# Two attention layers, second over a paged cache, with gated low-rank feed-forward

A Trainium2 kernel in raw Bass, and a series of changes to it. Each change is traced through the code, then its result is given.

Phase 1 runs causal attention for eight batch items: each slot interleaves item b's eight score groups with the projection of item b + 1 and the dense output of item b - 1. The tensor engine fills fixed PSUM banks, the scalar and vector engines empty them, gpsimd applies the rotary products and the sync engine issues DMAs. The tables for phase 2 (`cw`, `sw` and the masks) are made during phase 1. Phase 2 walks 8 groups by 8 items over a paged cache with operands split into high and low parts, and sums its output products in `hacc`; phase 3 applies the feed-forward. Counting semaphores between the five instruction streams order the accesses that cross streams; many thresholds are a multiple of the item number.

## The inputs

The reference program's inputs, by name, type and shape:

~~~text
x: float32 [8, 128, 512]
itok_B_1_7: int32 [8]
itok_Bx16_0_63: int32 [8, 16]
itok_B_207_1644: int32 [8]
L0_cond_weight: float32 [512, 512]
L0_cond_bias: float32 [512]
L0_cond_lora_a_weights: float32 [8, 16, 512]
L0_cond_lora_b_weights: float32 [8, 512, 16]
L0_cond_scaling_factors: float32 [8]
L0_attn_w_qkv: float32 [768, 512]
L0_attn_b_qkv: float32 [768]
L0_attn_w_dense: float32 [512, 512]
L0_attn_b_dense: float32 [512]
L0_cond2_Wq: float32 [4096, 512]
L0_cond2_Wk: float32 [1024, 512]
L0_cond2_Wv: float32 [1024, 512]
L0_cond2_Wo: float32 [512, 4096]
L0_cond2_q_norm_w: float32 [128]
L0_cond2_k_norm_w: float32 [128]
L0_cond2_k_cache: float32 [64, 32, 8, 128]
L0_cond2_v_cache: float32 [64, 32, 8, 128]
L0_ffn_W: float32 [512, 512]
L0_ffn_b: float32 [512]
L0_ffn_A: float32 [64, 512]
L0_ffn_B: float32 [512, 64]
L0_ffn_gate_w: float32 [4, 512]
L0_ffn_gate_b: float32 [4]
~~~

## The kernel

This version passes the check below. Parts that the changes do not touch are left out, as marked.

~~~python
from contextlib import ExitStack
import numpy as np
import concourse.bass as bass
from concourse import mybir
ALU = mybir.AluOpType
ACT = mybir.ActivationFunctionType
AX = mybir.AxisListType
F32 = mybir.dt.float32
F32R = mybir.dt.float32r
BF16 = mybir.dt.bfloat16
I32 = mybir.dt.int32
P = 128
B, S, D = 8, 128, 512
KT = D // P
H1, G1, D1 = 32, 8, 16
R1 = 16
C1 = 8
QKV1 = (H1 + 2 * G1) * D1
G, REP, HD = 8, 4, 128
PAGES, PSIZE, NPP = 64, 32, 16
L = PSIZE * NPP
LT = L // P
NT = LT + 1
QKV2 = (REP + 2) * HD
SCALE2 = 1.0 / float(np.sqrt(HD))
EPS = 1e-6
MASKED = -1e30
TWO_PI = (6.28125, 0.0019350051879882812, 3.019916050e-07)
RANKS = (8, 16, 32, 64)
MAXR, NR = 64, 4
W3 = D + NR + MAXR
def wait(eng, sem, value):
    if isinstance(value, int) and value <= 0:
        return
    eng.wait_ge(sem, value)
def hold(eng):
    eng.nop(nofuse=True)
def wide(ap, n):
    return ap.unsqueeze(2).broadcast_to([ap.shape[0], ap.shape[1], n])
def over(ap, n):
    return ap.unsqueeze(1).broadcast_to([ap.shape[0], n, ap.shape[1]])
def phase1(nc, t, x1t_h, x1t_l, ident, consts, raw, raw_in, x1_dram, kv_dram):
    with ExitStack() as ctx:
        sb = lambda n, s, d=F32: ctx.enter_context(nc.sbuf_tensor("a_" + n, s, d))
        sem = lambda n: ctx.enter_context(nc.semaphore("a_" + n))
        ps = ctx.enter_context(nc.psum_tensor("a_ps", [P, 8, 512], F32))
        SC, PT, CTX, M0, M1, M2 = (0, 1), (2, 3), 4, 5, 6, 7
        NQK = H1 + G1
# ... lines 49 to 104 left out
        def has_next(b):
            return not (isinstance(b, int) and b == B - 1)
        def has_last(b):
            return not (isinstance(b, int) and b == 0)
# ... lines 109 to 125 left out
            def load_in(b):
                wait(sp, xb_sb, b)
                sp.dma_start(xin[:], t["x"][bass.ds(b, 1)].rearrange("b s d -> (b s) d")).then_inc(xin_in, 16)
            def store(b):
                sp.wait_ge(x1_sb, b + 1)
                sp.dma_start(x1_dram[bass.ds(b, 1)].rearrange("b s d -> (b s) d"), x1[:]).then_inc(x1_out, 16)
# ... lines 132 to 143 left out
            def slot(b):
                if has_next(b):
                    load(b + 1)
                load_in(b)
                gather(b)
                if has_last(b):
                    store(b - 1)
# ... lines 151 to 155 left out
        def _(pe):
# ... lines 157 to 213 left out
            def turn_context(d):
                pe.wait_ge(cx_sb, d + 1)
                wait(pe, bd_sb, KT * (d + 2 if has_next(d) else d + 1))
                for k in range(KT):
                    mm = pe.transpose(ps[:, M2, k * P:(k + 1) * P], cx[:, k * P:(k + 1) * P], ident[:])
                mm.then_inc(cxt_ps, 1)
            def dense(d):
                pe.wait_ge(cxt_sb, d + 1)
                if has_next(d + 1) and has_next(d):
                    pe.wait_ge(low_sb, d + 3)
                wait(pe, xl_sb, d)
# ... lines 225 to 232 left out
            def slot(b):
                nxt, last = has_next(b), has_last(b)
                scores(b, 0)
                if last:
                    context(b - 1, 7)
                if nxt:
                    low_rank(b + 1)
                scores(b, 1)
                if nxt:
                    cond(b + 1)
                if last:
                    turn_context(b - 1)
                turn_probs(b, 0)
                scores(b, 2)
                turn_probs(b, 1)
                scores(b, 3)
                if last:
                    dense(b - 1)
                context(b, 0)
                turn_probs(b, 2)
                context(b, 1)
                scores(b, 4)
                if nxt:
                    project(b + 1)
                turn_probs(b, 3)
                context(b, 2)
                scores(b, 5)
                turn_probs(b, 4)
                context(b, 3)
                if last:
                    turn_x1(b - 1)
                scores(b, 6)
                turn_probs(b, 5)
                context(b, 4)
                scores(b, 7)
                if nxt:
                    turn(b + 1)
                turn_probs(b, 6)
                context(b, 5)
                context(b, 6)
                turn_probs(b, 7)
# ... lines 274 to 286 left out
        def _(act):
            def low_out(a):
                act.wait_ge(low_ps, a + 1)
                wait(act, yt_ps, a)
                act.activation(low[:], ps[0:R1, M0, 0:P], ACT.Copy, scale=ls[:, 0:1]).then_inc(low_sb, 1)
# ... lines 292 to 297 left out
            def qt_out(a):
                act.wait_ge(qt_ps, a + 1)
                wait(act, sc_ps, 8 * a)
                act.activation(qt[:].rearrange("p k s -> p (k s)"), ps[:, M1, :], ACT.Copy).then_inc(qt_sb, 1)
            def exponent(b, c):
                act.wait_ge(bias_sb, 8 * b + c + 1)
                wait(act, pt_ps, 8 * b + c - 1)
                for j in range(4):
                    h = 4 * c + j
                    op = act.activation(pr[:, c % 2, j], sm[:, c % 2, j], ACT.Exp, bias=nb[:, h:h + 1],
                                        scale=1.0 / D1, accum_out=rs[:, h:h + 1])
                op.then_inc(exp_done, 1)
            def probs_out(b, c):
                act.wait_ge(pt_ps, 8 * b + c + 1)
                wait(act, pv_done, 8 * b + c - 1)
                act.activation(pt[:, c % 2].rearrange("p j s -> p (j s)"), ps[:, PT[c % 2], :], ACT.Copy).then_inc(pt_sb[1], 1)
            def context_out(d):
                act.wait_ge(cxt_ps, d + 1)
                wait(act, de_ps, d)
                act.activation(cxt[:].rearrange("p k s -> p (k s)"), ps[:, M2, :], ACT.Copy).then_inc(cxt_sb, 1)
            def x1_high(d):
                act.wait_ge(xt_ps, d + 1)
                act.activation(x1t_h[:, bass.ds(d, 1)].rearrange("p b k s -> p (b k s)"), ps[:, M0, :], ACT.Copy).then_inc(xh_sb, 1)
            def slot(b):
                nxt, last = has_next(b), has_last(b)
                exponent(b, 0)
                if nxt:
                    low_out(b + 1)
                exponent(b, 1)
                if nxt:
                    y_out(b + 1)
                if last:
                    context_out(b - 1)
                exponent(b, 2)
                probs_out(b, 1)
                exponent(b, 3)
                exponent(b, 4)
                probs_out(b, 3)
                exponent(b, 5)
                if last:
                    x1_high(b - 1)
                exponent(b, 6)
                probs_out(b, 5)
                if nxt:
                    qt_out(b + 1)
                exponent(b, 7)
                probs_out(b, 7)
            load_tables(act)
            low_out(0)
            act.wait_ge(cond_in, 16 * len(cond_weights))
            y_out(0)
            table_sines(act)
            qt_out(0)
# ... lines 351 to 354 left out
        def _(dve):
            def qkv_out(a):
                dve.wait_ge(q_ps, a + 1)
                wait(dve, rope_ab, a)
                wait(dve, v_sb, a)
                dve.tensor_tensor(qkv[:, 0:D], ps[:, M2, :], b_qkv[:, 0:D], ALU.add)
                dve.wait_ge(kv_ps, a + 1)
                dve.tensor_tensor(qkv[:, D:], ps[:, M1, 0:QKV1 - D], b_qkv[:, D:], ALU.add).then_inc(qkv_sb, 1)
            def rope_sum(a):
                dve.wait_ge(rope_ab, a + 1)
                wait(dve, kt_ps, a)
                dve.tensor_tensor(qr[:], rope_a[:, 0:H1].rearrange("p h d -> p (h d)"),
                                  rope_b[:, 0:H1].rearrange("p h d -> p (h d)"), ALU.add)
                shape = [P, G1, 4, D1]
                dve.tensor_tensor(kr[:], rope_a[:, H1:].unsqueeze(2).broadcast_to(shape),
                                  rope_b[:, H1:].unsqueeze(2).broadcast_to(shape), ALU.add).then_inc(rope_done, 1)
            def keys_out(a, parts):
                dve.wait_ge(kt_ps, a + 1)
                wait(dve, sc_ps, 8 * a)
                for k in parts:
                    dve.tensor_tensor(bd[:, k], over(ps[:, M2, k * P:(k + 1) * P], 8), wide(blocks[:], P), ALU.mult).then_inc(bd_sb, 1)
            def mask(b, c):
                dve.wait_ge(sc_ps, 8 * b + c + 1)
                wait(dve, exp_done, 8 * b + c - 1)
                hold(dve)
                for j in range(4):
                    h = 4 * c + j
                    op = dve.tensor_tensor_reduce(sm[:, c % 2, j], ps[:, SC[c % 2], j * P:(j + 1) * P], causal[:], 1.0, MASKED,
                                                  ALU.add, ALU.max, mx[:, h:h + 1])
                op.then_inc(masked, 1)
                dve.wait_ge(masked, 8 * b + c + 1)
                dve.tensor_scalar(nb[:, 4 * c:4 * c + 4], mx[:, 4 * c:4 * c + 4], -1.0 / D1, None, ALU.mult).then_inc(bias_sb, 1)
            def probs_out(b, c):
                dve.wait_ge(pt_ps, 8 * b + c + 1)
                wait(dve, pv_done, 8 * b + c - 1)
                dve.tensor_copy(pt[:, c % 2].rearrange("p j s -> p (j s)"), ps[:, PT[c % 2], :]).then_inc(pt_sb[0], 1)
            def invert(b):
                dve.wait_ge(exp_done, 8 * (b + 1))
                wait(dve, cx_sb, b)
                dve.reciprocal(ri[:], rs[:]).then_inc(ri_sb, 1)
# ... lines 395 to 399 left out
                                  wide(ri[:], D1), ALU.mult).then_inc(cx_sb, 1)
            def residual(d):
                dve.wait_ge(de_ps, d + 1)
                dve.wait_ge(xb_sb, d + 1)
                wait(dve, xt_ps, d)
                wait(dve, x1_out, 16 * d)
                dve.tensor_tensor(x1[:], ps[:, M0, :], xb[:], ALU.add).then_inc(x1_sb, 1)
            def x1_rest(d):
                dve.wait_ge(xh_sb, d + 1)
                dve.tensor_tensor(x1t_l[:, bass.ds(d, 1)].rearrange("p b k s -> p (b k s)"), ps[:, M0, :],
                                  x1t_h[:, bass.ds(d, 1)].rearrange("p b k s -> p (b k s)"), ALU.subtract).then_inc(xl_sb, 1)
            def slot(b):
                nxt, last = has_next(b), has_last(b)
                mask(b, 0)
                if last:
                    normalize(b - 1)
                mask(b, 1)
                probs_out(b, 0)
                mask(b, 2)
                mask(b, 3)
                if last:
                    residual(b - 1)
                probs_out(b, 2)
                mask(b, 4)
                if not last:
                    table_products(dve)
                if nxt:
                    qkv_out(b + 1)
                mask(b, 5)
                probs_out(b, 4)
                mask(b, 6)
                if nxt:
                    rope_sum(b + 1)
                mask(b, 7)
                probs_out(b, 6)
                if nxt:
                    keys_out(b + 1, range(KT))
                if last:
                    x1_rest(b - 1)
                invert(b)
            table_angles(dve)
            dve.wait_ge(qkv_in, 16 * len(qkv_weights))
            qkv_out(0)
            rope_sum(0)
            dve.wait_ge(rest_in, 16 * len(rest))
            keys_out(0, range(KT))
            slots(dve, slot)
            normalize(B - 1)
            residual(B - 1)
            x1_rest(B - 1)
        @block.gpsimd
        def _(pool):
            def rope(a):
                pool.wait_ge(qkv_sb, a + 1)
                wait(pool, rope_done, a)
                qk = qkv[:, 0:NQK * D1].rearrange("p (h d) -> p h d", d=D1)
                half = D1 // 2
                pool.tensor_tensor(rope_a[:], qk, over(cos[:], NQK), ALU.mult)
                pool.tensor_tensor(rope_b[:, :, 0:half], qk[:, :, half:], over(sin[:, 0:half], NQK), ALU.mult)
                pool.tensor_tensor(rope_b[:, :, half:], qk[:, :, 0:half], over(sin[:, half:], NQK), ALU.mult).then_inc(rope_ab, 1)
            def values(a):
                pool.wait_ge(qkv_sb, a + 1)
                wait(pool, pv_done, 8 * a)
                hold(pool)
                pool.tensor_copy(v[:].rearrange("p g d -> p (g d)"), qkv[:, NQK * D1:]).then_inc(v_sb, 1)
            def with_bias(b):
                pool.wait_ge(xin_in, 16 * (b + 1))
                wait(pool, x1_sb, b)
                pool.tensor_tensor(xb[:], xin[:], b_dense[:], ALU.add).then_inc(xb_sb, 1)
            def slot(b):
                with_bias(b)
                if has_next(b):
                    rope(b + 1)
                    values(b + 1)
# ... lines 474 to 478 left out
def tables(nc, ctx, t, consts):
    mask_row, mask_col, cw, sw = consts
    sb = lambda n, s, d=F32: ctx.enter_context(nc.sbuf_tensor("t_" + n, s, d))
    sem = lambda n: ctx.enter_context(nc.semaphore("t_" + n))
# ... lines 483 to 498 left out
    def load_tables(act):
        for dst, name in loads:
            act.dma_start(dst[:], t[name]).then_inc(loaded, 16)
    done = [0]
    def then(dve, op):
        done[0] += 1
        op.then_inc(step, 1)
        dve.wait_ge(step, done[0])
    def table_angles(dve):
        dve.wait_ge(loaded, 16 * len(loads))
        then(dve, dve.tensor_copy(lenf[:], lens[:]))
        then(dve, dve.tensor_scalar(pos[:], lenf[:], token[:, 0:1], None, ALU.add))
        then(dve, dve.tensor_tensor(angle[:], wide(pos[:], HD // 2), over(inv[:], B), ALU.mult))
        then(dve, dve.tensor_scalar(turns[:], angle[:], 1.0 / (2 * np.pi), 12582912.0, ALU.mult, ALU.add))
        then(dve, dve.tensor_scalar(turns[:], turns[:], 12582912.0, None, ALU.subtract))
        for part in TWO_PI:
            then(dve, dve.scalar_tensor_tensor(out=angle[:], in0=turns[:], scalar=-part, in1=angle[:], op0=ALU.mult, op1=ALU.add))
        then(dve, dve.tensor_scalar(angle[:], angle[:], 3.1415925, -3.1415925, ALU.min, ALU.max))
        for b in range(B):
            dve.tensor_scalar(mask_row[:, b], key_row[:], lenf[:, b:b + 1], MASKED, ALU.is_ge, ALU.mult)
            dve.tensor_scalar(mask_col[:, b], key_col[:], lenf[:, b:b + 1], MASKED, ALU.is_ge, ALU.mult)
    def table_products(dve):
        dve.wait_ge(sines, 2)
        then(dve, dve.tensor_tensor(cosine[:], half_sine[:], half_sine[:], ALU.mult))
        then(dve, dve.tensor_scalar(cosine[:], cosine[:], -2.0, 1.0, ALU.mult, ALU.add))
        then(dve, dve.tensor_scalar(minus_sine[:], sine[:], -1.0, None, ALU.mult))
        then(dve, dve.tensor_scalar(norms[:, 0], norms[:, 0], SCALE2, None, ALU.mult))
        h = HD // 2
        for kind in range(2):
            lo, hi = norms[:, kind, 0:h], norms[:, kind, h:]
            dve.tensor_tensor(cw[:, :, kind, 0:h], cosine[:], over(lo, B), ALU.mult)
            dve.tensor_tensor(cw[:, :, kind, h:], cosine[:], over(hi, B), ALU.mult)
            dve.tensor_tensor(sw[:, :, kind, 0:h], minus_sine[:], over(hi, B), ALU.mult)
            dve.tensor_tensor(sw[:, :, kind, h:], sine[:], over(lo, B), ALU.mult)
    def table_sines(act):
        act.wait_ge(step, 9)
        act.activation(sine[:], angle[:], ACT.Sin).then_inc(sines, 1)
        act.activation(half_sine[:], angle[:], ACT.Sin, scale=0.5).then_inc(sines, 1)
    return load_tables, table_angles, table_products, table_sines
def phase2_consts(nc, ctx):
    sb = lambda n, s, d: ctx.enter_context(nc.sbuf_tensor(n, s, d))
    return (sb("mask_row", [P, B, L], BF16), sb("mask_col", [P, B, LT], F32),
            sb("cw", [P, B, 2, HD], F32), sb("sw", [P, B, 2, HD], F32))
class Item:
    def __init__(self, g, b):
        self.g, self.b = (g, b) if b < B else (g + 1, b - B)
        self.n = self.g * B + self.b
    def ahead(self, k):
        return Item(self.g, self.b + k)
    def before(self):
        if isinstance(self.n, int) and self.n == 0:
            return None
        return Item(self.g, self.b - 1) if self.b else Item(self.g - 1, B - 1)
    def exists(self):
        return not (isinstance(self.g, int) and self.g >= G)
def phase2(nc, t, x1t_h, x1t_l, ident, consts, raw, raw_in, w_h, w_l, hacc, kv_dram):
    mask_row, mask_col, cw, sw = consts
    with ExitStack() as ctx:
        sb = lambda n, s, d=F32: ctx.enter_context(nc.sbuf_tensor("b_" + n, s, d))
        sem = lambda n: ctx.enter_context(nc.semaphore("b_" + n))
        ps = ctx.enter_context(nc.psum_tensor("b_ps", [P, 8, 512], F32))
        MX, ST, OT, SM, PJQ, PJK = (0, 1), (2, 3), 4, 5, 6, 7
# ... lines 561 to 577 left out
        NP, NH = 4, 4
# ... lines 579 to 586 left out
        o_h, o_l = sb("o_h", [P, REP * P], F32R), sb("o_l", [P, REP * P], F32R)
        const_sb = sem("const_sb")
        wh_sb, wl_sb, cache_in = sem("wh_sb"), sem("wl_sb"), sem("cache_in")
        k_ps, q_ps, kc_ps, qt_ps, kn_ps = sem("k_ps"), sem("q_ps"), sem("kc_ps"), sem("qt_ps"), sem("kn_ps")
# ... lines 591 to 602 left out
            def head(g):
                for b in range(B):
                    slot(Item(g, b))
# ... lines 606 to 609 left out
        def flat(ap):
            return ap.rearrange("p a b -> p (a b)")
        def width_of(g, c):
            if isinstance(g, int) and g == G:
                return W3
            return QKV2 if c < KT else D
        block = ctx.enter_context(nc.Block())
        @block.sync
        def _(sp):
            def chunk(g, c):
                i = 8 * g + c
                wait(sp, wl_sb, i - KT + 1)
                if isinstance(g, int) and g == G:
                    src = t["w3"][c:c + 1]
                else:
                    src = t["w2"][bass.ds(g, 1), c] if c < KT else t["wo2"][bass.ds(g, 1), c - KT]
                sp.dma_start(raw[:, c % KT, 0:src.shape[-1]], src.rearrange("g p n -> (g p) n")).then_inc(raw_in[c % KT], 16)
            def rows(m):
# ... lines 628 to 631 left out
            def slot(m):
                if m.ahead(2).exists():
                    rows(m.ahead(2))
                if m.b == 3:
                    for c in range(KT):
                        chunk(m.g + 1, c)
                if m.b == 7 and m.ahead(1).exists():
                    for c in range(KT, 2 * KT):
                        chunk(m.g + 1, c)
# ... lines 641 to 646 left out
        def _(pe):
            def three(out, lhs, rhs, start=True, stop=True):
                pe.matmul(out, lhs[0], rhs[0], start=start, stop=False)
                pe.matmul(out, lhs[0], rhs[1], start=False, stop=False)
                return pe.matmul(out, lhs[1], rhs[0], start=False, stop=stop)
# ... lines 652 to 658 left out
            def project_kv(m):
                wait(pe, knl_sb, m.n)
                project(m, PJK, slice(REP * HD, QKV2), k_ps)
            def project_q(m):
                wait(pe, qtl_sb, m.n)
                project(m, PJQ, slice(0, REP * HD), q_ps)
# ... lines 665 to 676 left out
            def turn_new(m):
                pe.wait_ge(kcl_sb, m.n + 1)
                pe.transpose(ps[:, PJK, 0:P], ra[:, REP], ident[:]).then_inc(kn_ps, 1)
            def row_scores(m, i):
# ... lines 681 to 686 left out
                if i < REP:
                    mm = pe.matmul(ps[:, bank, :], qt_h[:, k, i * P:(i + 1) * P], kt_h[:, k, 0:L], start=True, stop=True)
                else:
                    for h in range(REP):
                        mm = pe.matmul(ps[:, bank, h * P:(h + 1) * P], qt_h[:, k, h * P:(h + 1) * P], kt_h[:, k, L:],
# ... lines 692 to 704 left out
            def values(m, i):
                k, j = m.b % 2, (NT * m.b + i) % NH
                if i == 0:
                    wait(pe, oraw_sb, m.n)
                    pe.wait_ge(vcl_sb, m.n + 1)
                pe.wait_ge(pl_sb, NT * m.n + i + 1)
                v = (v_h[:, k, i], v_l[:, k, i]) if i < LT else (vn_h[:, m.b % 4], vn_l[:, m.b % 4])
                three(ps[:, OT, :], v, (p_h[:, j], p_l[:, j]), i == 0, i == LT).then_inc(pv_ps, 1)
            def sums(m):
                pe.wait_ge(psum_sb, LT * (m.n + 1))
                wait(pe, h_sb, m.n)
                for h in range(REP):
                    mm = pe.matmul(ps[:, SM, h:h + 1], psum[:, h * P:(h + 1) * P], ones[:], start=True, stop=True)
                mm.then_inc(sum_ps, 1)
            def spread(m):
                pe.wait_ge(rdiag_sb, m.n + 1)
                pe.wait_ge(rdiagl_sb, m.n + 1)
                pe.matmul(ps[:, SM, :], ones_r[:], flat(rdiag_h[:]), start=True, stop=False)
                pe.matmul(ps[:, SM, :], ones_r[:], flat(rdiag_l[:]), start=False, stop=True).then_inc(spread_ps, 1)
            def out_product(m):
                pe.wait_ge(ol_sb, m.n + 1)
                pe.wait_ge(wl_sb, 8 * (m.g + 1))
                for h in range(REP):
                    tile = slice(h * P, (h + 1) * P)
                    mm = three(ps[:, SM, :], (o_h[:, tile], o_l[:, tile]), (wo_h[:, h], wo_l[:, h]), h == 0, h == REP - 1)
                mm.then_inc(wo_ps, 1)
            def slot(m):
                one, two, last = m.ahead(1), m.ahead(2), m.before()
                scores(m, 0)
                scores(m, 1)
                if one.exists():
                    turn_cache(one)
                scores(m, 2)
                if last:
                    spread(last)
                values(m, 0)
                if one.exists():
                    turn_q(one)
                    turn_new(one)
                scores(m, 3)
                values(m, 1)
                if one.exists():
                    row_scores(one, 0)
                    row_scores(one, 1)
                scores(m, 4)
                values(m, 2)
                if last:
                    out_product(last)
                if one.exists():
                    row_scores(one, 2)
                if one.exists():
                    row_scores(one, 3)
                if two.exists():
                    project_q(two)
                if one.exists():
                    row_scores(one, 4)
                if two.exists():
                    project_kv(two)
                values(m, 3)
                values(m, 4)
                sums(m)
            pe.wait_ge(const_sb, 5)
            zero, one = Item(0, 0), Item(0, 1)
            project_q(zero)
            project_kv(zero)
            turn_cache(zero)
            turn_q(zero)
            turn_new(zero)
            project_q(one)
            project_kv(one)
            for i in range(NT):
                row_scores(zero, i)
            slots(pe, slot)
            spread(Item(G - 1, B - 1))
            out_product(Item(G - 1, B - 1))
        @block.scalar
        def _(act):
            def weights(g, cs):
                for c in cs:
                    i = 8 * g + c
                    act.wait_ge(raw_in[c % KT], 16 * (2 * g + c // KT + 1))
                    if c == 0:
                        wait(act, q_ps, 8 * g)
                    if c == KT:
                        wait(act, wo_ps, 8 * g)
                    width = width_of(g, c)
                    dst = w_h[:, c, 0:width] if c < KT else wo_h[:, c - KT]
                    act.activation(dst, raw[:, c % KT, 0:width], ACT.Copy).then_inc(wh_sb, 1)
            def new_kv(m):
# ... lines 794 to 811 left out
            def cache_keys(m):
                act.wait_ge(kc_ps, m.n + 1)
                wait(act, st_ps, NT * (m.n - 1))
                act.activation(kt_h[:, m.b % 2, 0:L], ps[:, PJK, :], ACT.Copy).then_inc(kch_sb, 1)
            def cache_values(m):
                act.wait_ge(cache_in, 16 * (m.n + 1))
                wait(act, pv_ps, NT * (m.n - 1))
                act.activation(v_h[:, m.b % 2], cache[:, :, HD:], ACT.Copy).then_inc(vch_sb, 1)
            def queries(m):
                act.wait_ge(qt_ps, m.n + 1)
                act.activation(qt_h[:, m.b % 2], ps[:, PJQ, :], ACT.Copy).then_inc(qth_sb, 1)
            def new_keys(m):
                act.wait_ge(kn_ps, m.n + 1)
                act.activation(kt_h[:, m.b % 2, L:], ps[:, PJK, 0:P], ACT.Copy).then_inc(knh_sb, 1)
            def exponent(m, i):
                s = NT * m.b + i
                act.wait_ge(st_ps, NT * m.n + i + 1)
                wait(act, pl_sb, NT * m.n + i + 1 - NP)
                before = LT * m.n + i if i == 4 else LT * (m.n - 1) + i + 1
                before = LT * m.n + 1 if i == 4 else before
                wait(act, psum_sb, before)
                bias = mask_col[:, m.b, i:i + 1] if i < LT else 0.0
                act.activation(pf[:, s % NP], ps[:, ST[s % 2], :], ACT.Exp, bias=bias).then_inc(exp_sb, 1)
            def high(m, i):
# ... lines 836 to 839 left out
            def output_raw(m):
                act.wait_ge(pv_ps, NT * (m.n + 1))
                wait(act, ol_sb, m.n)
                act.activation(on[:], ps[:, OT, :], ACT.Copy).then_inc(oraw_sb, 1)
# ... lines 844 to 847 left out
            def slot(m):
                one, two = m.ahead(1), m.ahead(2)
                exponent(m, 0)
                high(m, 0)
                exponent(m, 1)
                if one.exists():
                    cache_keys(one)
                high(m, 1)
                exponent(m, 2)
                high(m, 2)
                if one.exists():
                    queries(one)
                    new_keys(one)
                if m.before():
                    output(m.before())
                exponent(m, 3)
                high(m, 3)
                if one.exists():
                    cache_values(one)
                if m.b == 6:
                    weights(m.g + 1, range(KT))
                exponent(m, 4)
                high(m, 4)
                if m.b == 0:
                    weights(m.g, range(KT, 2 * KT))
                if two.exists():
                    squares(two)
                    new_kv(two)
                output_raw(m)
                if two.exists():
                    normalize(two)
# ... lines 879 to 893 left out
        def _(dve):
            def weights(g, cs):
                for c in cs:
                    dve.wait_ge(wh_sb, 8 * g + c + 1)
                    width = width_of(g, c)
                    h, l = (w_h[:, c, 0:width], w_l[:, c, 0:width]) if c < KT else (wo_h[:, c - KT], wo_l[:, c - KT])
                    dve.tensor_tensor(l, raw[:, c % KT, 0:width], h, ALU.subtract).then_inc(wl_sb, 1)
            def new_values(m):
                dve.wait_ge(vnh_sb, m.n + 1)
                dve.tensor_tensor(vn_l[:, m.b % 4], ps[:, PJK, HD:2 * HD], vn_h[:, m.b % 4], ALU.subtract).then_inc(vnl_sb, 1)
            def cache_keys(m):
                dve.wait_ge(kch_sb, m.n + 1)
                dve.tensor_tensor(kt_l[:, m.b % 2, 0:L], ps[:, PJK, :], kt_h[:, m.b % 2, 0:L], ALU.subtract).then_inc(kcl_sb, 1)
# ... lines 907 to 915 left out
            def rope(m):
                dve.wait_ge(rab_sb, m.n + 1)
                dve.wait_ge(rb_sb, m.n + 1)
                dve.tensor_tensor(ra[:], ra[:], rb[:], ALU.add).then_inc(rope_sb, 1)
            def queries(m):
                dve.wait_ge(qth_sb, m.n + 1)
                dve.tensor_tensor(qt_l[:, m.b % 2], ps[:, PJQ, :], qt_h[:, m.b % 2], ALU.subtract).then_inc(qtl_sb, 1)
            def new_keys(m):
                dve.wait_ge(knh_sb, m.n + 1)
                dve.tensor_tensor(kt_l[:, m.b % 2, L:], ps[:, PJK, 0:P], kt_h[:, m.b % 2, L:], ALU.subtract).then_inc(knl_sb, 1)
            def maxima(m, i):
# ... lines 927 to 929 left out
                if i < REP:
                    wait(dve, mx_sb, NT * m.n + i - (1 if i else 2))
                    hold(dve)
                    dve.tensor_tensor_reduce(unread[:, i % 2], ps[:, bank, :], mask_row[:, m.b], 1.0, MASKED, ALU.add, ALU.max,
                                             m_old[:, i:i + 1]).then_inc(mx_sb, 1)
                else:
                    dve.tensor_reduce(m_new[:], ps[:, bank, :].rearrange("p (h s) -> p h s", h=REP), AX.X, ALU.max).then_inc(mx_sb, 1)
            def diagonal(m):
# ... lines 938 to 942 left out
            def low(m, i):
                s = NT * m.b + i
                dve.wait_ge(ph_sb, NT * m.n + i + 1)
                dve.tensor_tensor(p_l[:, s % NH], pf[:, s % NP], p_h[:, s % NH], ALU.subtract).then_inc(pl_sb, 1)
            def invert(m):
                dve.wait_ge(sum_ps, m.n + 1)
                wait(dve, rdiag_sb, m.n)
                wait(dve, spread_ps, m.n)
                dve.reciprocal(rinv[:], ps[:, SM, 0:REP]).then_inc(rinv_sb, 1)
                dve.wait_ge(rinv_sb, m.n + 1)
                dve.tensor_copy(rinv_h[:], rinv[:]).then_inc(rinvh_sb, 1)
                dve.wait_ge(rinvh_sb, m.n + 1)
                dve.tensor_tensor(rinv_l[:], rinv[:], rinv_h[:], ALU.subtract).then_inc(rinvl_sb, 1)
                dve.wait_ge(rinvl_sb, m.n + 1)
                dve.tensor_tensor(rdiag_l[:], over(ident[:], REP), wide(rinv_l[:], P), ALU.mult).then_inc(rdiagl_sb, 1)
            def divide(m):
                dve.wait_ge(spread_ps, m.n + 1)
                dve.wait_ge(oraw_sb, m.n + 1)
                wait(dve, ol_sb, m.n)
                dve.tensor_tensor(on[:], ps[:, SM, :], on[:], ALU.mult).then_inc(on_sb, 1)
            def output(m):
                dve.wait_ge(oh_sb, m.n + 1)
                dve.tensor_tensor(o_l[:], on[:], o_h[:], ALU.subtract).then_inc(ol_sb, 1)
            def accumulate(m):
                dve.wait_ge(wo_ps, m.n + 1)
                if not isinstance(m.n, int) or m.n:
                    wait(dve, h_sb, m.n)
                else:
                    dve.wait_ge(const_sb, 4)
                dve.tensor_tensor(hacc[:, m.b], ps[:, SM, :], hacc[:, m.b], ALU.add).then_inc(h_sb, 1)
            def slot(m):
                one, two, last = m.ahead(1), m.ahead(2), m.before()
                if last:
                    invert(last)
                if one.exists():
                    rope_swapped(one)
                low(m, 0)
                if one.exists():
                    rope(one)
                    cache_keys(one)
                low(m, 1)
                if last:
                    divide(last)
                low(m, 2)
                if one.exists():
                    queries(one)
                    new_keys(one)
                if last:
                    output(last)
                if one.exists():
                    maxima(one, 0)
                low(m, 3)
                if one.exists():
                    maxima(one, 1)
                if m.b == 6:
                    weights(m.g + 1, range(KT))
                if last:
                    accumulate(last)
                if one.exists():
                    maxima(one, 2)
                low(m, 4)
                if m.b == 0:
                    weights(m.g, range(KT, 2 * KT))
                if one.exists():
                    maxima(one, 3)
                    maxima(one, 4)
                    diagonal(one)
                if two.exists():
                    new_values(two)
            dve.memset(ones[:], 1.0).then_inc(const_sb, 1)
            dve.memset(hacc[:], 0.0).then_inc(const_sb, 1)
            dve.memset(minus_ones[:].bitcast(F32), -1.0).then_inc(const_sb, 1)
            dve.memset(ones_r[:].bitcast(F32), 1.0).then_inc(const_sb, 1)
            zero, one = Item(0, 0), Item(0, 1)
            weights(0, range(KT))
            new_values(zero)
            rope_swapped(zero)
            cache_keys(zero)
            rope(zero)
            queries(zero)
            new_keys(zero)
            new_values(one)
            for i in range(NT):
                maxima(zero, i)
            diagonal(zero)
            slots(dve, slot)
            last = Item(G - 1, B - 1)
            invert(last)
            divide(last)
            output(last)
            accumulate(last)
        @block.gpsimd
        def _(pool):
            def rms(m):
                pool.wait_ge(sq_sb, m.n + 1)
                wait(pool, tq_sb, m.n)
                hold(pool)
                pool.tensor_scalar(rstd[:], ss[:], 1.0 / HD, EPS, ALU.mult, ALU.add).then_inc(ms_sb, 1)
                pool.wait_ge(ms_sb, m.n + 1)
                pool.tensor_tensor(rstd[:], rstd[:], half[:], ALU.pow).then_inc(rstd_sb, 1)
            def rope(m):
                pool.wait_ge(tq_sb, m.n + 1)
                wait(pool, kn_ps, m.n)
                pool.tensor_tensor(ra[:, 0:REP], tq[:, 0:REP], over(cw[:, m.b, 0], REP), ALU.mult)
                pool.tensor_tensor(ra[:, REP], tq[:, REP], cw[:, m.b, 1], ALU.mult).then_inc(rab_sb, 1)
# ... lines 1048 to 1051 left out
            def cache_values(m):
                pool.wait_ge(vch_sb, m.n + 1)
                pool.tensor_tensor(v_l[:, m.b % 2], cache[:, :, HD:], v_h[:, m.b % 2], ALU.subtract).then_inc(vcl_sb, 1)
            def add(m, i):
                s = NT * m.b + i
                pool.wait_ge(exp_sb, NT * m.n + i + 1)
                if i == 1:
                    wait(pool, sum_ps, m.n)
                    first = pf[:, (s - 1) % NP]
                else:
                    pool.wait_ge(psum_sb, LT * m.n + i - 1)
                    first = psum[:]
                pool.tensor_tensor(psum[:], first, pf[:, s % NP], ALU.add).then_inc(psum_sb, 1)
            def slot(m):
                one, two, last = m.ahead(1), m.ahead(2), m.before()
                if last:
                    inverses(last)
                if one.exists():
                    rope(one)
                add(m, 1)
                add(m, 2)
                add(m, 3)
                if one.exists():
                    cache_values(one)
                add(m, 4)
                if two.exists():
                    rms(two)
            pool.memset(half[:], -0.5).then_inc(const_sb, 1)
            pool.wait_ge(const_sb, 5)
            zero, one = Item(0, 0), Item(0, 1)
            rms(zero)
            rope(zero)
            cache_values(zero)
            rms(one)
            slots(pool, slot)
            inverses(Item(G - 1, B - 1))
def phase3(nc, t, ident, w_h, w_l, hacc, x1_dram, out):
    with ExitStack() as ctx:
        sb = lambda n, s, d=F32: ctx.enter_context(nc.sbuf_tensor("c_" + n, s, d))
        sem = lambda n: ctx.enter_context(nc.semaphore("c_" + n))
        ps = ctx.enter_context(nc.psum_tensor("c_ps", [P, 8, 512], F32))
        HT, F, GL, LO = (0, 1), (2, 3), (4, 5), (6, 7)
        NX = NR + MAXR
        bt = sb("bt", [MAXR, D])
        b_ffn = sb("b_ffn", [P, D])
        b_gate = sb("b_gate", [P, NR])
        first = sb("first", [P, NR])
        most = sb("most", [P, MAXR])
        x1 = sb("x1", [P, B, D])
        ht_h, ht_l = sb("ht_h", [P, 2, KT, P], F32R), sb("ht_l", [P, 2, KT, P], F32R)
        sc = sb("sc", [P, 2, NR])
        top = sb("top", [P, 2])
        weight = sb("weight", [P, 2, NR])
# ... lines 1105 to 1113 left out
        def flat(ap):
            return ap.rearrange("p a b -> p (a b)")
# ... lines 1116 to 1128 left out
        def _(pe):
            def turn(b):
                wait(pe, htl_sb, b - 1)
                for i in range(KT):
                    mm = pe.transpose(ps[:, HT[b % 2], i * P:(i + 1) * P], hacc[:, b, i * P:(i + 1) * P], ident[:])
                mm.then_inc(ht_ps, 1)
            def product(bank, b, cols, closed):
                h, l = (ht_h[:, b % 2], ht_l[:, b % 2])
                for i in range(KT):
                    pe.matmul(bank, h[:, i], w_h[:, i, cols], start=i == 0, stop=False)
                    pe.matmul(bank, h[:, i], w_l[:, i, cols], start=False, stop=False)
                    mm = pe.matmul(bank, l[:, i], w_h[:, i, cols], start=False, stop=closed and i == KT - 1)
                return mm
            def gate(b):
# ... lines 1143 to 1145 left out
            def ffn(b):
                wait(pe, y_sb, b - 1)
                product(ps[:, F[b % 2], :], b, slice(0, D), False)
# ... lines 1149 to 1153 left out
            def add_low_rank(b):
                pe.wait_ge(lowt_sb, b + 1)
                pe.matmul(ps[:, F[b % 2], :], lowt[:, b % 2], bt[:], start=False, stop=True).then_inc(f_ps, 1)
# ... lines 1157 to 1183 left out
        def _(dve):
            def h_rest(b):
                dve.wait_ge(hth_sb, b + 1)
                dve.tensor_tensor(flat(ht_l[:, b % 2]), ps[:, HT[b % 2], :], flat(ht_h[:, b % 2]), ALU.subtract).then_inc(htl_sb, 1)
            h_rest(0)
            dve.wait_ge(weights_in, 16 * len(weights))
            for b in range(B):
                k = b % 2
                dve.wait_ge(gl_ps, b + 1)
                dve.tensor_tensor(sc[:, k], ps[:, GL[k], 0:NR], b_gate[:], ALU.add).then_inc(sc_sb, 1)
                dve.wait_ge(sc_sb, b + 1)
                dve.tensor_reduce(top[:, k:k + 1], sc[:, k], AX.X, ALU.max).then_inc(top_sb, 1)
# ... lines 1196 to 1208 left out
                wait(dve, stored[k], 16 * (b // 2))
                dve.tensor_tensor(y[:, k], ps[:, F[k], :], x1[:, b], ALU.add).then_inc(y_sb, 1)
        @block.gpsimd
        def _(pool):
            pool.wait_ge(weights_in, 16 * len(weights))
            pool.wait_ge(x1_in, 16)
            for b in range(B):
                pool.tensor_tensor(x1[:, b], x1[:, b], b_ffn[:], ALU.add).then_inc(xb_sb, 1)
def build_program(nc, t, out):
    x1_dram = nc.dram_tensor("x1", [B, S, D], F32).ap()
    kv_dram = nc.dram_tensor("kv_of_batch", [B, G, L, 2 * HD], F32).ap()
    with ExitStack() as ctx:
        sb = lambda n, s, d=F32: ctx.enter_context(nc.sbuf_tensor(n, s, d))
        ident = sb("ident", [P, P])
        raw = sb("raw", [P, KT, QKV2])
        raw_in = [ctx.enter_context(nc.semaphore(f"raw_in{c}")) for c in range(KT)]
        with ExitStack() as inner:
            sb2 = lambda n, s, d: inner.enter_context(nc.sbuf_tensor(n, s, d))
# ... lines 1227 to 1249 left out
    def by_kind(w):
        w = w.reshape(G1, 6, D1, *w.shape[1:])
        return np.concatenate([w[:, 0:4].reshape(H1 * D1, *w.shape[3:]), w[:, 4].reshape(G1 * D1, *w.shape[3:]),
                               w[:, 5].reshape(G1 * D1, *w.shape[3:])])
# ... lines 1254 to 1283 left out
def kernel(**inputs):
# ... lines 1285 to 1288 left out
    t = {name: nc.dram_tensor(f"in_{name}", a.shape, mybir.dt.from_np(a.dtype), kind="ExternalInput").ap()
         for name, a in arrays.items()}
    out = nc.dram_tensor("out", [B, S, D], F32, kind="ExternalOutput").ap()
# ... lines 1292 to 1295 left out
~~~

## The check

Each version is built for the chip and then run in the instruction-level simulator with its race detector on. The run must end, and the outputs must be finite and agree with the reference within bounds. A version can fail by a data race (a PSUM bank conflict among them), a semaphore race, a deadlock, NaN or inf, wrong values, a read of memory that it has not written, or a refusal by the build. The simulator fills memory that was never written with NaN and refuses most reads of bytes that still belong to an earlier tile.

## Change 1, to the kernel above

~~~diff
--- before.py
+++ after.py
@@ -431,9 +431,11 @@
                 if nxt:
                     rope_sum(b + 1)
                 mask(b, 7)
+                if nxt:
+                    keys_out(b + 1, range(1))
                 probs_out(b, 6)
                 if nxt:
-                    keys_out(b + 1, range(KT))
+                    keys_out(b + 1, range(1, KT))
                 if last:
                     x1_rest(b - 1)
                 invert(b)
@@ -763,7 +765,7 @@
                 values(m, 3)
                 values(m, 4)
                 sums(m)
-            pe.wait_ge(const_sb, 5)
+            pe.wait_ge(const_sb, 4)
             zero, one = Item(0, 0), Item(0, 1)
             project_q(zero)
             project_kv(zero)
@@ -965,11 +967,11 @@
                 dve.tensor_tensor(o_l[:], on[:], o_h[:], ALU.subtract).then_inc(ol_sb, 1)
             def accumulate(m):
                 dve.wait_ge(wo_ps, m.n + 1)
-                if not isinstance(m.n, int) or m.n:
+                if isinstance(m.g, int) and m.g == 0:
+                    dve.tensor_copy(hacc[:, m.b], ps[:, SM, :]).then_inc(h_sb, 1)
+                else:
                     wait(dve, h_sb, m.n)
-                else:
-                    dve.wait_ge(const_sb, 4)
-                dve.tensor_tensor(hacc[:, m.b], ps[:, SM, :], hacc[:, m.b], ALU.add).then_inc(h_sb, 1)
+                    dve.tensor_tensor(hacc[:, m.b], ps[:, SM, :], hacc[:, m.b], ALU.add).then_inc(h_sb, 1)
             def slot(m):
                 one, two, last = m.ahead(1), m.ahead(2), m.before()
                 if last:
@@ -1077,7 +1079,7 @@
                 if two.exists():
                     rms(two)
             pool.memset(half[:], -0.5).then_inc(const_sb, 1)
-            pool.wait_ge(const_sb, 5)
+            pool.wait_ge(const_sb, 4)
             zero, one = Item(0, 0), Item(0, 1)
             rms(zero)
             rope(zero)
~~~

This change splits phase 1's `keys_out` around `probs_out(b, 6)`, lowers two waits on `const_sb` from 5 to 4, and lets `accumulate` copy into `hacc` in group 0. Two things are to be checked: whether `const_sb` at 4 guarantees that every constant read afterwards, `half` and `ones_r` included, is written, and whether the memset of `hacc` is ordered before the first copy into it.

Five instructions raise `const_sb` by 1 each: the vector memsets of `ones`, `hacc`, `minus_ones` and `ones_r`, and the gpsimd memset of `half`. No line orders the two engines here, so the value 4 arises in two ways: `half` with the first three vector memsets, leaving `ones_r` open, or all four vector memsets, leaving `half` open. The tensor stream's `pe.wait_ge(const_sb, 4)` can pass on either set, so it does not say that `ones_r` is written. `spread` reads `ones_r` behind `rdiagl_sb` as well, so a chip need not go wrong there; the check refuses the ambiguous wait itself.

The gpsimd wait at 4 is a second fault of the same kind. It stands behind that stream's own memset, while the tensor wait opens its stream.

Both sets contain the memset of `hacc`, second in the strict FIFO vector queue. The first copy waits for `wo_ps` at 1, raised by `out_product` behind the tensor wait, so that order holds. The version ends in a semaphore race on `const_sb`.

Verdict: it fails with a semaphore race.

Result: the version failed with a semaphore race.

~~~text
SemaphoreRace: PE (I-2595) waits for semaphore $147 b_const_sb >= 4, which can be met by Pool (I-9816) (incremented it to 1), DVE (I-7939) (incremented it to 2), DVE (I-7940) (incremented it to 3), DVE (I-7941) (incremented it to 4) and also by DVE (I-7939) (incremented it to 2), DVE (I-7940) (incremented it to 3), DVE (I-7941) (incremented it to 4), DVE (I-7942) (incremented it to 5): on hardware the wait may pass after either.
~~~

## Change 2, to the kernel above

~~~diff
--- before.py
+++ after.py
@@ -965,11 +965,11 @@
                 dve.tensor_tensor(o_l[:], on[:], o_h[:], ALU.subtract).then_inc(ol_sb, 1)
             def accumulate(m):
                 dve.wait_ge(wo_ps, m.n + 1)
-                if not isinstance(m.n, int) or m.n:
+                if isinstance(m.g, int) and m.g == 0:
+                    dve.tensor_copy(hacc[:, m.b], ps[:, SM, :]).then_inc(h_sb, 1)
+                else:
                     wait(dve, h_sb, m.n)
-                else:
-                    dve.wait_ge(const_sb, 4)
-                dve.tensor_tensor(hacc[:, m.b], ps[:, SM, :], hacc[:, m.b], ALU.add).then_inc(h_sb, 1)
+                    dve.tensor_tensor(hacc[:, m.b], ps[:, SM, :], hacc[:, m.b], ALU.add).then_inc(h_sb, 1)
             def slot(m):
                 one, two, last = m.ahead(1), m.ahead(2), m.before()
                 if last:
~~~

This change makes `accumulate` copy the product into `hacc` where the group is the Python integer 0, without the wait on `const_sb`, and add to it elsewhere. Two things are to be checked: whether the memset of `hacc` is ordered before the first copy through `wo_ps`, and whether every slice `hacc[:, m.b]` holds zero or its earlier sum wherever the add is taken.

The memset of `hacc` is one of five increments of `const_sb`, four from the vector engine and one from gpsimd. `pe.wait_ge(const_sb, 5)` opens the tensor stream, so all five memsets are complete before any matmul of phase 2. `out_product` of `Item(0, 0)` comes behind it and raises `wo_ps` to 1 with its last matmul. `accumulate` waits for `wo_ps` at `m.n + 1`, which is 1 here. The chain memset, `const_sb`, `wo_ps`, copy is closed without the dropped wait.

In group 0 the slots b = 1 to 7 accumulate items 0 to 6, so copies write slices 0 to 6. Item 7 comes from `before()` as `Item(self.g - 1, B - 1)`. With a run-time index it takes the add, onto the memset's zeros; with an integer it takes the copy; both leave the product. Every add waits for `h_sb` at `m.n`, so all earlier accumulations are complete. Both branches raise `h_sb` once per item, so `sums`, which waits for it at `m.n`, still rewrites bank `SM` after the read.

Verdict: it passes the check.

Result: the version passed the check.

## Change 3, to the kernel above

~~~diff
--- before.py
+++ after.py
@@ -421,8 +421,6 @@
                     residual(b - 1)
                 probs_out(b, 2)
                 mask(b, 4)
-                if not last:
-                    table_products(dve)
                 if nxt:
                     qkv_out(b + 1)
                 mask(b, 5)
@@ -440,6 +438,7 @@
             table_angles(dve)
             dve.wait_ge(qkv_in, 16 * len(qkv_weights))
             qkv_out(0)
+            table_products(dve)
             rope_sum(0)
             dve.wait_ge(rest_in, 16 * len(rest))
             keys_out(0, range(KT))
~~~

This change moves the call of `table_products` from the first slot of phase 1's vector stream to its prologue, between `qkv_out(0)` and `rope_sum(0)`. Two things are to be checked: whether `sines` can reach 2 without anything that the vector engine issues after that wait, and whether `angle`, `norms` and the sine tables are complete when `table_products` reads them.

On the activation stream `table_sines` follows `low_out(0)`, the `cond_in` wait and `y_out(0)`. In a slot `y_out(b + 1)` is issued before `exponent(b, 2)`, and `mask(b, 4)`, which precedes `qkv_out(b + 1)` on the vector stream, waits for `exp_done` at 8b + 3, which includes that exponent. So an item's `low_out` and `y_out` need nothing from its `qkv_out` or `rope_sum`. `table_sines` adds only `act.wait_ge(step, 9)`, and `table_angles` raises `step` to 9 ahead of `qkv_out(0)`. `sines` reaches 2 without `rope_sum(0)`.

The nine `then` calls are `lenf`, `pos`, the first `angle`, two for `turns`, three parts of `TWO_PI` and the clamp, so both activations read the final `angle`. `dve.wait_ge(sines, 2)` needs both increments, hence `sine` and `half_sine`. `norms` is local to `tables`, whose printed loads raise `loaded`, awaited in full by `table_angles`. The slot's call is gone, so one call scales `norms[:, 0]` once, and `step` 10 to 13 are awaited before `cw` and `sw` are written.

Verdict: it passes the check.

Result: the version passed the check.

## Change 4, on top of change 3

~~~diff
--- before.py
+++ after.py
@@ -429,11 +429,13 @@
                 if nxt:
                     rope_sum(b + 1)
                 mask(b, 7)
+                if last:
+                    x1_rest(b - 1)
+                if nxt:
+                    keys_out(b + 1, range(1))
                 probs_out(b, 6)
                 if nxt:
-                    keys_out(b + 1, range(KT))
-                if last:
-                    x1_rest(b - 1)
+                    keys_out(b + 1, range(1, KT))
                 invert(b)
             table_angles(dve)
             dve.wait_ge(qkv_in, 16 * len(qkv_weights))
~~~

This change moves `x1_rest(b - 1)` and the first block of `keys_out(b + 1)` ahead of `probs_out(b, 6)`, leaving the other blocks after it. Two things are to be checked: whether `xh_sb` and `kt_ps` can reach their awaited values without the increment of `pt_sb[0]` by `probs_out(b, 6)`, and whether every score matmul reading the old `bd[:, 0]` has finished before its earlier rewrite.

`x1_rest(b - 1)` waits for `xh_sb` at b, raised by `x1_high(b - 1)`, which follows `exponent(b, 5)` and waits only for `xt_ps` from `turn_x1(b - 1)`. `mask(b, 7)` has already waited for `exp_done` at 8b + 6, the exponents 0 to 5, and for `sc_ps` at 8b + 8, and `turn_x1(b - 1)` precedes `scores(b, 6)` on the tensor stream. `turn(b + 1)`, which feeds `kt_ps`, precedes `turn_probs(b, 6)`, and `probs_out(b, 6)` itself waits for `pt_ps` at 8b + 7 from that turn. The tensor stream thus passes `turn(b + 1)` before `probs_out(b, 6)` can run, and `rope_sum(b + 1)` stands ahead of `mask(b, 7)`. Neither count needs that increment of `pt_sb[0]`.

`keys_out(b + 1, range(1))` waits for `sc_ps` at 8(b + 1): all eight score groups of item b are finished before `bd[:, 0]` is rewritten. The blocks still raise `bd_sb` in the order 0 to 3, and `turn_context(b)` waits for `KT * (b + 2)` before bank `M2` is rewritten.

Verdict: it passes the check.

Result: the version passed the check.

## Change 5, on top of change 4

~~~diff
--- before.py
+++ after.py
@@ -421,6 +421,8 @@
                     residual(b - 1)
                 probs_out(b, 2)
                 mask(b, 4)
+                if not last:
+                    table_products(dve)
                 if nxt:
                     qkv_out(b + 1)
                 mask(b, 5)
@@ -429,18 +431,17 @@
                 if nxt:
                     rope_sum(b + 1)
                 mask(b, 7)
-                if last:
-                    x1_rest(b - 1)
                 if nxt:
                     keys_out(b + 1, range(1))
                 probs_out(b, 6)
                 if nxt:
                     keys_out(b + 1, range(1, KT))
+                if last:
+                    x1_rest(b - 1)
                 invert(b)
             table_angles(dve)
             dve.wait_ge(qkv_in, 16 * len(qkv_weights))
             qkv_out(0)
-            table_products(dve)
             rope_sum(0)
             dve.wait_ge(rest_in, 16 * len(rest))
             keys_out(0, range(KT))
~~~

This change returns `table_products` to the first slot and `x1_rest(b - 1)` to the place before `invert(b)`, keeping `keys_out` split around `probs_out(b, 6)`. Two things are to be checked: whether `kt_ps` can reach the count for `keys_out(b + 1, range(1))` before `probs_out(b, 6)` runs, and whether `table_products` runs exactly once, so that `norms[:, 0]` is scaled once.

The tensor stream issues `scores(b, 7)`, `turn(b + 1)`, then `turn_probs(b, 6)`. `probs_out(b, 6)` waits for `pt_ps` at 8b + 7, which comes from that `turn_probs`, so the tensor engine must already be past `turn(b + 1)` when `probs_out(b, 6)` starts. `rope_sum(b + 1)`, which makes the rotated keys, stands ahead of `mask(b, 7)` on the vector stream. `kt_ps` therefore reaches b + 2 with `probs_out(b, 6)` outstanding. The early block also waits for `sc_ps` at 8(b + 1), so `bd[:, 0]` has no reader left, and `bd_sb` still counts blocks 0 to 3 in order. `x1_rest(b - 1)` waits for `xh_sb`, raised by `x1_high(b - 1)` ahead of `exponent(b, 6)`.

`has_last(b)` is false only for the integer 0, so `if not last` traces one call of `table_products`, in slot 0, and the prologue holds none. `norms[:, 0]` is multiplied by `SCALE2` once. `table_sines` precedes every exponent on the activation stream, and `mask(0, 4)` has already waited for `exp_done` at 3, so the wait for `sines` at 2 ends, and `step` runs from 10 to 13.

Verdict: it passes the check.

Result: the version passed the check.

## Change 6, on top of change 4

~~~diff
--- before.py
+++ after.py
@@ -421,6 +421,8 @@
                     residual(b - 1)
                 probs_out(b, 2)
                 mask(b, 4)
+                if not last:
+                    table_products(dve)
                 if nxt:
                     qkv_out(b + 1)
                 mask(b, 5)
~~~

This change puts a call of `table_products` back into the first slot, after `mask(b, 4)`, while the call in the prologue stays. Two things are to be checked: whether `norms[:, 0]`, scaled in place, carries `SCALE2` exactly once when phase 2 uses `cw`, and whether the repeated writes of `cosine`, `minus_sine`, `cw` and `sw` are ordered after the earlier accesses to them.

The version it starts from calls `table_products` once, after `qkv_out(0)`. That call multiplies `norms[:, 0]` by `SCALE2` in place. `has_last(b)` is false for the integer 0, so slot 0 now calls it again after `mask(0, 4)`, and no line reloads `norms` between. After the second call `norms[:, 0]` carries `SCALE2` squared, 1/128 in place of 1/sqrt(128), and the products written last to `cw[:, :, 0]` and `sw[:, :, 0]` use it.

The rewritten tables are touched in phase 1 only by the vector stream, a strict FIFO queue. `rope_sum(0)`, `keys_out(0, range(KT))` and five `mask` calls, each with its own wait on `masked`, lie between the two calls, and inside the second `then` awaits `step` 14 to 17. `cosine` and `minus_sine` are recomputed from `half_sine` and `sine`, which nothing changes, so they repeat their values.

Phase 2's `rope` forms the queries from `tq[:, 0:REP]` and `cw[:, m.b, 0]`. Scores are smaller by a factor of about 11.3, the weights come out too even, and the output has wrong values.

Verdict: it gives wrong values.

Result: the version gave wrong values.

~~~text
output 0 (8, 128, 512): relative error 9.402e-01 (under 2e-2 is asked for); farthest at (7, 68, 175): 47.772132873535156 for 1488.173095703125
~~~
